# A change to a kernel

A Trainium2 kernel in raw Bass. Each change is traced through the code before it is run; then its result is given, and at the end why.

## The inputs

From the reference program:

~~~python
kernel_name = 'mk_gnn_preln_d4_gnn_r64_a2ced2'
~~~

The reference program's inputs, by name, type and shape:

~~~text
x: float32 [100000, 64]
src: int32 [50000]
dst: int32 [50000]
edge_attr_32: float32 [50000, 32]
edge_type_8: int32 [50000]
edge_weight1: float32 [50000, 1]
L0_gnn_W: float32 [64, 64]
L0_gnn_b: float32 [64]
L1_gnn_weight: float32 [8, 64, 64]
L2_gnn_q1_w: float32 [64, 64]
L2_gnn_q1_b: float32 [64]
L2_gnn_k1_w: float32 [64, 64]
L2_gnn_k1_b: float32 [64]
L2_gnn_v1_w: float32 [64, 64]
L2_gnn_v1_b: float32 [64]
L2_gnn_e1_w: float32 [32, 64]
L2_gnn_s1_w: float32 [64, 64]
L2_gnn_s1_b: float32 [64]
L2_gnn_q2_w: float32 [64, 64]
L2_gnn_q2_b: float32 [64]
L2_gnn_k2_w: float32 [64, 64]
L2_gnn_k2_b: float32 [64]
L2_gnn_v2_w: float32 [64, 64]
L2_gnn_v2_b: float32 [64]
L2_gnn_e2_w: float32 [32, 64]
L2_gnn_s2_w: float32 [64, 64]
L2_gnn_s2_b: float32 [64]
L2_gnn_skip_w: float32 [128, 64]
L2_gnn_skip_b: float32 [64]
L3_gnn_W1: float32 [64, 32]
L3_gnn_b1: float32 [32]
L3_gnn_W2: float32 [32, 64]
L3_gnn_b2: float32 [64]
~~~

## The kernel

This version passes the check below. Parts that the changes do not touch are left out, as marked.

~~~python
import numpy as np
import concourse.bass as bass
from concourse import mybir
from contextlib import ExitStack
fp32 = mybir.dt.float32
i32 = mybir.dt.int32
bf16 = mybir.dt.bfloat16
fp16 = mybir.dt.float16
ALU = mybir.AluOpType
ACT = mybir.ActivationFunctionType
AXX = mybir.AxisListType.X
P = 128
D = 64
DE = 32
MID = 32
# ... lines 16 to 18 left out
J = 16
CHUNK = P * J
STEPS = 49
NP = STEPS * CHUNK
LASTP = (N - (STEPS - 1) * CHUNK) // J
B = 8
T = STEPS * B
SPARE = 2 * B * P
SLOTS = 4
FULL = E // T
REST = E - FULL * T
COLS = STEPS * J
# ... lines 31 to 33 left out
assert (N - (STEPS - 1) * CHUNK) % J == 0 and FULL == P - 1 and NP >= N
class Batch:
    def __init__(self, number, slot, nth):
        self.number, self.slot, self.nth = number, slot, nth
def pipeline(eng, *stages, slots=2, oldest_first=False, order=None):
    if order is None:
        order = [(d, stage) for d, stage in enumerate(stages) if stage is not None]
        if oldest_first:
            order.reverse()
    deepest = max(d for d, _ in order)
    def peeled(c):
        for d, stage in order:
            if 0 <= c - d < STEPS:
                stage(Batch(c - d, (c - d) % slots, (c - d) // slots + 1))
    lead = -(-deepest // slots) * slots
    end = STEPS // slots * slots
    for c in range(lead):
        peeled(c)
    with eng.Fori(lead // slots, end // slots) as i:
        for k in range(slots):
            for d, stage in order:
                stage(Batch(i * slots + (k - d), (k - d) % slots, i + ((k - d) // slots + 1)))
    for c in range(end, STEPS + deepest):
        peeled(c)
def nothing(b):
# ... lines 59 to 97 left out
def once_past(eng, sem, b, back):
    if not (isinstance(b.number, int) and b.number < back):
        eng.wait_ge(sem, b.number - (back - 1))
# ... lines 101 to 108 left out
def build(nc, a, out):
    with ExitStack() as ctx:
# ... lines 111 to 130 left out
        g.ident = keep("ident", [P, P])
# ... lines 132 to 142 left out
        g.norm = keep("norm", [P, T])
# ... lines 144 to 189 left out
def setup(nc, g, a):
    w = g.w
    with Room(nc, g, "setup") as r:
# ... lines 193 to 196 left out
        before, after = r.sb("before", [P, P]), r.sb("after", [P, P])
# ... lines 198 to 201 left out
        with nc.Block() as block:
            @block.vector
            def _(dve):
# ... lines 205 to 209 left out
                nc.vector.memset(g.norm[:, :], 0.0)
# ... lines 211 to 230 left out
                link(nc.vector.tensor_scalar(diag[:, 0, :], g.ident[:, :], g.dst_f[:, 0:1], None, ALU.mult))
                nc.vector.tensor_scalar(diag[:, 1, :], g.ident[:, :], g.dst_f[:, T - 1:T], None, ALU.mult).then_inc(dve_diag, 1)
# ... lines 233 to 256 left out
            def _(pool):
# ... lines 258 to 262 left out
                nc.gpsimd.affine_select(out=g.ident[:, :], in_=g.zeros[:, 0:P], compare_op=ALU.not_equal, fill=1.0,
# ... lines 264 to 271 left out
            def _(sp):
# ... lines 273 to 277 left out
                edge_load(sp, g.norm, a["edge_weight1"].rearrange("e o -> (e o)"), loaded)
# ... lines 279 to 314 left out
def degrees(nc, g):
    with Room(nc, g, "deg") as r:
# ... lines 317 to 324 left out
        link_s, ready, hot, used, counted, root, rooted = (r.sem(n) for n in ("link", "ready", "hot", "used", "counted", "root", "rooted"))
        HALVES = ((0, 512), (512, COLS))
        with nc.Block() as block:
# ... lines 328 to 332 left out
            def _(dve):
                link = Link(dve, link_s)
                link(nc.vector.memset(blank[:, :], 0.0))
                for k, index in enumerate((g.src_f, g.dst_f)):
# ... lines 337 to 355 left out
                pipeline(dve, one_hot)
                dve.wait_ge(counted, 1)
                for k, to in enumerate((g.dis, g.dinv)):
                    link(nc.vector.tensor_scalar(to[:, :], counts[k][:, 0:COLS], 1.0, None, ALU.add))
                    link(nc.vector.reciprocal(to[:, :], to[:, :]))
                nc.vector.sem_inc(root, 1)
            @block.tensor
            def _(pe):
# ... lines 364 to 376 left out
                pipeline(pe, count)
# ... lines 378 to 382 left out
            def _(act):
                act.wait_ge(root, 1)
                nc.scalar.activation(g.dis[:, :], g.dis[:, :], ACT.Sqrt)
                nc.scalar.activation(g.dinv[:, :], g.dinv[:, :], ACT.Sqrt).then_inc(rooted, 1)
                act.wait_ge(rooted, 1)
def transpose_pairs(nc, to, src, ident, n):
    for k in range(n):
        last = nc.tensor.transpose(to[:, k * P:(k + 1) * P], src[:, k * P:(k + 1) * P], ident[:, :])
    return last
def times(nc, to, left, weight, n, start=True, stop=True):
    wide = weight.shape[1]
    for k in range(n):
        last = nc.tensor.matmul(to[:, k * wide:(k + 1) * wide], left[:, k * P:(k + 1) * P], weight[:, :],
                                start=start, stop=stop, skip_group_check=not (start and stop))
    return last
# ... lines 398 to 401 left out
def diffusion_dense(nc, g, a):
    W = J * D
    with Room(nc, g, "dd") as r:
# ... lines 405 to 412 left out
        x_free, o_free, link_s, squared, centred, summed, rooted, normed, turned, evac, product, h_made, mixed, relued, scaled, ready, cleared, lo_made, blended = (r.sem(n) for n in (
            "x_free", "o_free", "link", "squared", "centred", "summed", "rooted", "normed", "turned", "evac", "product", "h_made", "mixed", "relued", "scaled", "ready", "cleared", "lo_made", "blended"))
        with nc.Block() as block:
            @block.sync
            def _(sp):
                sp.sem_inc(x_free, SLOTS)
                view = a["x"]
                def load(b):
                    sp.wait_ge(x_free, b.number + 1)
                    if isinstance(b.number, int) and b.number == STEPS - 1:
                        sp.dma_start(x[b.slot][LASTP:P, :], g.zeros[LASTP:P, :]).then_inc(cleared, 16)
                        sp.wait_ge(cleared, 16)
                        sp.dma_start(x[b.slot][0:LASTP, :], view[(STEPS - 1) * CHUNK:N, :].rearrange("(p j) d -> p (j d)", j=J)).then_inc(x_in[b.slot], 16)
                    else:
                        whole = view[0:(STEPS - 1) * CHUNK, :].rearrange("(c p j) d -> c p (j d)", p=P, j=J)
                        sp.dma_start(x[b.slot][:, :], whole[b.number]).then_inc(x_in[b.slot], 16)
                pipeline(sp, load, slots=SLOTS)
            @block.vector
            def _(dve):
                link = Link(dve, link_s)
                def centre(b):
                    s = b.slot
                    link.restart()
                    dve.wait_ge(x_in[s], 16 * b.nth)
                    mean_off(nc, link, x[s][:, :], cen[s][:, :], sums[:, s, :], J).then_inc(centred, 1)
# ... lines 438 to 441 left out
                def scale(b):
                    s = b.slot
                    dve.wait_ge(rooted, b.number + 1)
                    link(nc.vector.reciprocal(sd[:, s, :], sd[:, s, :]))
                    nc.vector.tensor_tensor(grouped(cen[s][:, :], D), grouped(cen[s][:, :], D), spread(sd[:, s, :], D), ALU.mult).then_inc(normed, 1)
# ... lines 447 to 461 left out
                pipeline(dve, order=[(4, finish), (1, variance), (2, scale), (3, close), (0, centre)], slots=SLOTS)
            @block.scalar
            def _(act):
                def norm(b):
                    s = b.slot
                    act.wait_ge(centred, b.number + 1)
                    if not (isinstance(b.number, int) and b.number < 2):
                        act.wait_ge(summed, b.number - 1)
                    nc.scalar.activation(sq[s % 2][:, :], cen[s][:, :], ACT.Square).then_inc(squared, 1)
                def root(b):
                    s = b.slot
                    act.wait_ge(summed, b.number + 1)
                    nc.scalar.activation(sd[:, s, :], sd[:, s, :], ACT.Sqrt, bias=g.eps[:, :], scale=1.0 / D).then_inc(rooted, 1)
                def turn(b):
                    s = b.slot
                    act.wait_ge(turned, b.number + 1)
                    nc.scalar.activation(hT[s % 2][:, :], psT[s % 2][:, :], ACT.Relu).then_inc(evac, 1)
                def positive(b):
                    act.wait_ge(h_made, b.number + 1)
                    nc.scalar.activation(rl[b.slot % 2][:, :], h0[b.slot % 2][:, :], ACT.Relu, scale=1.5).then_inc(relued, 1)
# ... lines 482 to 487 left out
                def landed(b):
# ... lines 489 to 491 left out
                pipeline(act, order=[(1, norm), (1, root), (2, turn), (3, positive), (4, store), (5, landed)], slots=SLOTS)
            @block.tensor
            def _(pe):
                def turn(b):
                    s = b.slot
                    pe.wait_ge(normed, b.number + 1)
                    transpose_pairs(nc, psT[s % 2], cen[s], g.ident, J // 2).then_inc(turned, 1)
                    pe.wait_ge(evac, b.number + 1)
                    pe.wait_ge(scaled, b.number + 1)
                    times(nc, psH[s % 2], hT[s % 2], g.w["w0"], J // 2).then_inc(product, 1)
                pipeline(pe, turn, slots=SLOTS)
            @block.gpsimd
            def _(pool):
# ... lines 505 to 516 left out
                pipeline(pool, mix, slots=SLOTS)
# ... lines 518 to 527 left out
def diffusion_edges(nc, g):
    W = B * D
    with Room(nc, g, "de") as r:
# ... lines 531 to 544 left out
        with nc.Block() as block:
            @block.gpsimd
            def _(pool):
# ... lines 548 to 550 left out
                def fetch(b):
# ... lines 552 to 557 left out
                def both(f, d):
                    for t in range(B):
# ... lines 560 to 563 left out
                        if d is not None:
                            s = d.slot
                            if not (isinstance(d.number, int) and d.number == 0 and t < 2):
# ... lines 567 to 569 left out
                for c in (0, 1):
                    fetch(Batch(c, c, 1))
                    both(Batch(c, c, 1), None)
                with pool.Fori(1, STEPS // 2) as i:
                    for k in range(2):
                        f, d = Batch(i * 2 + k, k, i + 1), Batch(i * 2 + k - 2, k, i)
                        add(d)
                        fetch(f)
                        both(f, d)
                last, d = Batch(STEPS - 1, 0, STEPS // 2 + 1), Batch(STEPS - 3, 0, STEPS // 2)
                add(d)
                fetch(last)
                both(last, d)
                for d in (Batch(STEPS - 2, 1, 0), Batch(STEPS - 1, 0, 0)):
# ... lines 584 to 588 left out
            def _(dve):
                link = Link(dve, link_s)
                dve.wait_ge(mask, 1)
                def equal(b):
                    s = b.slot
                    src = g.src_f[:, bass.ds(b.number * B, B)]
                    nc.vector.tensor_tensor(diag[:, :, :], each_group(g.ident[:, :], B), spread(src, P), ALU.mult).then_inc(dve_diag, 1)
# ... lines 596 to 602 left out
                    if not (isinstance(b.number, int) and b.number < 2):
# ... lines 604 to 614 left out
            def _(pe):
                def turn(b):
                    pe.wait_ge(dve_diag, b.number + 1)
                    for h in range(2):
                        last = nc.tensor.matmul(ps_src[:, h * 512:(h + 1) * 512], g.ones[:, :],
                                                diag[:, :, :].rearrange("p b q -> p (b q)")[:, h * 512:(h + 1) * 512], start=True, stop=True)
                    last.then_inc(src_rows, 1)
# ... lines 622 to 631 left out
                pipeline(pe, turn, merge)
def pipeline_from_two(eng, *stages):
    first, second = stages
    def at(c, k=None):
        return Batch(c, c % 2, c // 2 + 1)
# ... lines 637 to 639 left out
    with eng.Fori(1, STEPS // 2) as i:
        first(Batch(i * 2, 0, i + 1))
        second(Batch(i * 2 - 1, 1, i))
        first(Batch(i * 2 + 1, 1, i + 1))
        second(Batch(i * 2, 0, i + 1))
    first(at(STEPS - 1))
    second(at(STEPS - 2))
    second(at(STEPS - 1))
def diffusion_close(nc, g):
    W = J * D
    with Room(nc, g, "dc") as r:
# ... lines 651 to 654 left out
        with nc.Block() as block:
            @block.sync
            def _(sp):
# ... lines 658 to 662 left out
                pipeline(sp, load, slots=SLOTS)
            @block.vector
            def _(dve):
# ... lines 666 to 673 left out
                pipeline(dve, close, slots=SLOTS)
            @block.scalar
            def _(act):
# ... lines 677 to 681 left out
                def landed(b):
                    act.wait_ge(stored[b.slot], 32 * b.nth)
                    act.sem_inc(free, 1)
                pipeline(act, store, None, landed, slots=SLOTS, oldest_first=True)
# ... lines 686 to 689 left out
        before = tot[slot][:, (t - 1) * width:t * width] if t else tot[1 - slot][:, (B - 1) * width:B * width]
        ins = nc.vector.scalar_tensor_tensor(tot[slot][:, t * width:(t + 1) * width], before,
                                             g.goes_on[:, bass.ds(b.number * B + t, 1)],
                                             msg[:, t * width:(t + 1) * width], ALU.mult, ALU.add)
        if t < B - 1:
            link(ins)
    return ins
def seam(nc, g, r, agg, tot, width):
    carried = r.sb("seam_carried", [P, width])
    ps = r.ps("seam_ps", [P, width])
    product, summed, put = (r.sem("seam_" + n) for n in ("product", "summed", "put"))
    with nc.Block() as block:
        @block.tensor
        def _(pe):
            nc.tensor.matmul(ps[:, :], g.seam_sum[:, :], tot[:, (B - 1) * width:B * width], start=True, stop=True).then_inc(product, 1)
        @block.gpsimd
        def _(pool):
            pool.wait_ge(summed, 1)
            add_rows(nc, carried, agg, g.seam_to, put, groups=1)
            pool.wait_ge(put, 16)
        @block.vector
        def _(dve):
            dve.wait_ge(product, 1)
            nc.vector.tensor_copy(carried[:, :], ps[:, :]).then_inc(summed, 1)
def relation_edges(nc, g):
    W = B * D
    with Room(nc, g, "re") as r:
        rows, hT, tot, cen = ([r.sb(f"{n}{k}", [P, W]) for k in range(2)] for n in ("rows", "hT", "tot", "cen"))
        take, put = ([r.sb(f"{n}{k}", [P, B], i32) for k in range(2)] for n in ("take", "put"))
        sq, msg = (r.sb(n, [P, W]) for n in ("sq", "msg"))
        sums, sd = r.sb("sums", [P, B]), r.sb("sd", [P, B])
        rel = r.sb("rel", [P, RELS])
        coef = r.sb("coef", [P, B, RELS])
        picked = [r.sb(f"picked{k}", [P, RELS * D]) for k in range(2)]
        psT = r.ps("psT", [P, W])
        psR = [r.ps(f"psR{k}", [P, RELS * D]) for k in range(4)]
        got, stored = ([r.sem(f"{n}{k}") for k in range(2)] for n in ("got", "stored"))
        free, sum_free, link_s, relno, staged, staged_put, centred, squared, summed, rooted, normed, turned, evac, product, read, reduced, ready = (r.sem(n) for n in (
            "free", "sum_free", "link", "relno", "staged", "staged_put", "centred", "squared", "summed", "rooted", "normed", "turned", "evac", "product", "read", "reduced", "ready"))
        with nc.Block() as block:
            @block.gpsimd
            def _(pool):
                nc.gpsimd.iota(rel[:, :], pattern=[[1, RELS]], base=0, channel_multiplier=0,
                               allow_small_or_imprecise_dtypes=True).then_inc(relno, 1)
                pool.sem_inc(free, 2)
                pool.sem_inc(sum_free, 2)
                def fetch(b):
                    s = b.slot
                    held(pool, free, b.number + 1, g.passed)
                    nc.gpsimd.tensor_copy(take[s][:, :], g.src_rows[:, bass.ds(b.number * B, B)]).then_inc(staged, 1)
                    held(pool, staged, b.number + 1, g.passed)
                    gather(nc, rows[s], g.x1, take[s], got[s])
                def send(b):
                    s = b.slot
                    held(pool, ready, b.number + 1, g.passed)
                    nc.gpsimd.tensor_copy(put[s][:, :], g.last_rows[:, bass.ds(b.number * B, B)]).then_inc(staged_put, 1)
                    held(pool, staged_put, b.number + 1, g.passed)
                    add_rows(nc, tot[s], g.x2, put[s], stored[s])
# ... lines 748 to 766 stand in the diff
                    link(nc.vector.reciprocal(sd[:, :], sd[:, :]))
                    nc.vector.tensor_tensor(grouped(cen[s][:, :], D), grouped(cen[s][:, :], D), spread(sd[:, :], D), ALU.mult).then_inc(normed, 1)
                def pick(b):
                    s = b.slot
                    at = bass.ds(b.number * B, B)
                    link(nc.vector.tensor_tensor(coef[:, :, :], each_group(rel[:, :], B), spread(g.etype_f[:, at], RELS), ALU.is_equal))
                    link(nc.vector.tensor_tensor(coef[:, :, :], coef[:, :, :], spread(g.norm[:, at], RELS), ALU.mult))
                    def own(t):
                        dve.wait_ge(product, b.number * B + t + 1)
                        if t >= 2:
                            dve.wait_ge(reduced, b.number * B + (t - 1))
                        nc.vector.tensor_tensor(grouped(picked[t % 2][:, :], D), grouped(psR[t % 4][:, :], D),
                                                spread(coef[:, t, :], D), ALU.mult).then_inc(read, 1)
                    own(0)
                    for t in range(B):
                        if t + 1 < B:
                            own(t + 1)
                        dve.wait_ge(read, b.number * B + t + 1)
                        nc.vector.tensor_reduce(msg[:, t * D:(t + 1) * D], picked[t % 2][:, :].rearrange("p (r o) -> p o r", r=RELS), AXX, ALU.add).then_inc(reduced, 1)
                    dve.wait_ge(reduced, b.number * B + B)
# ... lines 787 to 803 stand in the diff
                    pe.wait_ge(normed, b.number + 1)
                    transpose_pairs(nc, psT, cen[b.slot], g.ident, B // 2).then_inc(turned, 1)
                def relate(b):
                    s = b.slot
                    pe.wait_ge(evac, b.number + 1)
                    for t in range(B):
                        if not (isinstance(b.number, int) and b.number == 0 and t < 4):
                            pe.wait_ge(read, b.number * B + (t - 3))
# ... lines 812 to 823 stand in the diff
        scores = r.sb("scores", [P, T])
        values = r.sb("values", [P, T * D])
        attention_scores(nc, g, name, nodes, normalise, weights, biases, dense, scores, values)
        segment_softmax(nc, g, name, scores)
        attention_sums(nc, g, name, acc, scores, values)
def attention_scores(nc, g, name, nodes, normalise, weights, biases, dense, scores, values):
    W = B * D
    C = J * D
    wq, wk, wv, we = (g.w[n] for n in weights)
    bq, bk, bv = (g.w[n] for n in biases)
    pieces = [(h, n) for n in range(len(dense)) for h in range(2)]
    M = len(pieces)
    with Room(nc, g, name + "s") as r:
        ends = [r.sb(f"ends{k}", [P, C]) for k in range(SLOTS)]
        xd = [r.sb(f"xd{k}", [P, C]) for k in range(2)]
        ea = [r.sb(f"ea{k}", [P, B * DE]) for k in range(2)]
        outs = [[r.sb(f"out{n}{k}", [P, C]) for k in range(2)] for n in range(len(dense))]
        take_s, take_d = ([r.sb(f"{n}{k}", [P, B], i32) for k in range(SLOTS)] for n in ("take_s", "take_d"))
        hsT, hdT, eaT, xT = ([r.sb(f"{n}{k}", [P, w]) for k in range(2)] for n, w in (("hsT", W), ("hdT", W), ("eaT", B * DE), ("xT", C)))
        q, k_ = r.sb("q", [P, W]), r.sb("k", [P, W])
        if normalise:
            sq = [r.sb(f"sq{k}", [P, C]) for k in range(2)]
            sums, sd = r.sb("sums", [P, 2, J]), [r.sb(f"sd{k}", [P, 2, J]) for k in range(2)]
        psS, psD, psE, psQ, psK, psV, psX, psY = (r.ps(n, [P, 512]) for n in ("psS", "psD", "psE", "psQ", "psK", "psV", "psX", "psY"))
        got, ea_in, stored = ([r.sem(f"{n}{k}") for k in range(SLOTS)] for n in ("got", "ea_in", "stored"))
        (o_free, staged, link_s, centred, squared, summed, rooted, normed, turned, evac, turned_h, evac_h, product, used,
         piece, piece_read) = (r.sem(n) for n in (
             "o_free", "staged", "link", "centred", "squared", "summed", "rooted", "normed", "turned", "evac",
             "turned_h", "evac_h", "product", "used", "piece", "piece_read"))
        with nc.Block() as block:
            @block.gpsimd
            def _(pool):
                def fetch(b):
                    s = b.slot
                    if not (isinstance(b.number, int) and b.number < SLOTS):
                        held(pool, turned_h, b.number - (SLOTS - 1), g.passed)
                    nc.gpsimd.tensor_copy(take_s[s][:, :], g.src_rows[:, bass.ds(b.number * B, B)])
                    nc.gpsimd.tensor_copy(take_d[s][:, :], g.dst_rows[:, bass.ds(b.number * B, B)]).then_inc(staged, 1)
                    held(pool, staged, b.number + 1, g.passed)
                    gather(nc, ends[s][:, 0:W], nodes, take_s[s], got[s])
                    gather(nc, ends[s][:, W:C], nodes, take_d[s], got[s])
                pipeline(pool, order=[(0, fetch), (SLOTS, nothing)], slots=SLOTS)
            @block.sync
            def _(sp):
                rows = g.attr.rearrange("(p c t) d -> c p (t d)", p=P, t=B)
                sp.sem_inc(o_free, 2)
                def load(b):
                    once_past(sp, turned_h, b, 2)
                    sp.dma_start(ea[b.slot % 2][:, :], rows[b.number]).then_inc(ea_in[b.slot], 16)
                    sp.dma_start(xd[b.slot % 2][:, :], chunk_of(nodes, b.number)).then_inc(ea_in[b.slot], 16)
                def store(b):
                    sp.wait_ge(piece_read, b.number * M + M)
                    for n, (_, _, to) in enumerate(dense):
                        sp.dma_start(chunk_of(to, b.number), outs[n][b.slot % 2][:, :]).then_inc(stored[b.slot], 16)
                def landed(b):
                    sp.wait_ge(stored[b.slot], 16 * len(dense) * b.nth)
                    sp.sem_inc(o_free, 1)
                pipeline(sp, order=[(0, load), (3, store), (4, landed)], slots=SLOTS)
            def inputs_ready(eng, b):
                eng.wait_ge(got[b.slot], 16 * 2 * B * b.nth)
                eng.wait_ge(ea_in[b.slot], 32 * b.nth)
            @block.tensor
            def _(pe):
                def turn(b):
                    s = b.slot
                    if normalise:
                        pe.wait_ge(normed, b.number + 1)
                    inputs_ready(pe, b)
                    e, x = ends[s], xd[s % 2]
                    once_past(pe, evac_h, b, 1)
                    transpose_pairs(nc, psS, e[:, 0:W], g.ident, B // 2)
# ... lines 895 to 902 stand in the diff
                    once_past(pe, used, b, 1)
                    times(nc, psQ, hdT[s % 2], wq, B // 2)
                    for to, w in ((psK, wk), (psV, wv)):
                        for h in range(2):
                            nc.tensor.matmul(to[:, h * 256:(h + 1) * 256], eaT[s % 2][:, h * P:(h + 1) * P], we[:, :], start=True, stop=False,
                                             skip_group_check=True)
                            for k in range(2):
                                j = 2 * h + k
# ... lines 911 to 924 stand in the diff
                    for e, x in enumerate((ends[b.slot], xd[b.slot % 2])):
                        act.wait_ge(centred, b.number * 2 + (e + 1))
                        once_past(act, rooted, b, 1)
                        nc.scalar.activation(sq[e][:, :], x[:, :], ACT.Square).then_inc(squared, 1)
                def root(b):
                    act.wait_ge(summed, b.number * 2 + 2)
                    nc.scalar.activation(sd[b.slot % 2][:, :, :], sd[b.slot % 2][:, :, :], ACT.Sqrt, bias=g.eps[:, :], scale=1.0 / D).then_inc(rooted, 1)
                def turn(b):
                    s = b.slot
                    act.wait_ge(turned, b.number + 1)
                    once_past(act, product, b, 2)
                    nc.scalar.activation(hsT[s % 2][:, :], psS[:, :], ACT.Relu)
                    nc.scalar.activation(hdT[s % 2][:, :], psD[:, :], ACT.Relu)
                    nc.scalar.activation(eaT[s % 2][:, :], psE[:, 0:B * DE], ACT.Copy)
                    if not (isinstance(b.number, int) and b.number < 2):
                        act.wait_ge(piece, (b.number - 1) * M)
                    nc.scalar.activation(xT[s % 2][:, 0:W], psX[:, :], ACT.Relu).then_inc(evac, 1)
                    act.wait_ge(turned_h, b.number + 1)
                    nc.scalar.activation(xT[s % 2][:, W:C], psX[:, :], ACT.Relu).then_inc(evac_h, 1)
                if normalise:
                    pipeline(act, order=[(1, root), (1, turn), (0, square), (4, nothing)], slots=SLOTS)
                else:
                    pipeline(act, order=[(1, turn), (4, nothing)], slots=SLOTS)
            @block.vector
            def _(dve):
                link = Link(dve, link_s)
                def centre(b):
                    s = b.slot
                    inputs_ready(dve, b)
                    for e, x in enumerate((ends[s], xd[s % 2])):
                        mean_off(nc, link, x[:, :], x[:, :], sums[:, e, :], J).then_inc(centred, 1)
                def variance(b):
                    for e in range(2):
                        dve.wait_ge(squared, b.number * 2 + (e + 1))
                        nc.vector.tensor_reduce(sd[b.slot % 2][:, e, :], grouped(sq[e][:, :], D), AXX, ALU.add).then_inc(summed, 1)
                def scale(b):
                    s = b.slot
                    root = sd[s % 2]
                    dve.wait_ge(rooted, b.number + 1)
                    link(nc.vector.reciprocal(root[:, :, :], root[:, :, :]))
                    for e, x in enumerate((ends[s], xd[s % 2])):
                        last = nc.vector.tensor_tensor(grouped(x[:, :], D), grouped(x[:, :], D), spread(root[:, e, :], D), ALU.mult)
                    last.then_inc(normed, 1)
                def score(b):
                    s = b.slot
                    dve.wait_ge(product, b.number + 1)
                    nc.vector.tensor_tensor(grouped(q[:, :], D), grouped(psQ[:, :], D), each_group(bq[:, :], B), ALU.add)
                    nc.vector.tensor_tensor(grouped(values[:, bass.ds(b.number * W, W)], D), grouped(psV[:, :], D), each_group(bv[:, :], B), ALU.add)
                    nc.vector.tensor_tensor(grouped(k_[:, :], D), grouped(psK[:, :], D), each_group(bk[:, :], B), ALU.add).then_inc(used, 1)
                    dve.wait_ge(used, b.number + 1)
                    link(nc.vector.tensor_tensor(q[:, :], q[:, :], k_[:, :], ALU.mult))
                    link(nc.vector.tensor_reduce(scores[:, bass.ds(b.number * B, B)], grouped(q[:, :], D), AXX, ALU.add))
                    link.restart()
                def take(b):
                    s = b.slot % 2
                    dve.wait_ge(o_free, b.number + 1)
                    for m, (h, n) in enumerate(pieces):
                        dve.wait_ge(piece, b.number * M + (m + 1))
                        nc.vector.tensor_tensor(grouped(outs[n][s][:, h * W:(h + 1) * W], D), grouped(psY[:, :], D),
                                                each_group(g.w[dense[n][1]][:, :], B), ALU.add).then_inc(piece_read, 1)
                if normalise:
                    pipeline(dve, order=[(1, variance), (1, scale), (2, score), (0, centre), (2, take)], slots=SLOTS)
                else:
                    pipeline(dve, order=[(2, score), (2, take)], slots=SLOTS)
def segment_softmax(nc, g, name, scores):
    with Room(nc, g, name + "m") as r:
# ... lines 991 to 1001 left out
        with nc.Block() as block:
# ... lines 1003 to 1008 left out
            def _(act):
                act.wait_ge(shifted, 1)
                nc.scalar.activation(scores[:, :], scores[:, :], ACT.Exp, scale=0.125).then_inc(exped, 1)
            @block.vector
            def _(dve):
# ... lines 1014 to 1023 left out
                for k, m in enumerate((g.first_first, g.first_last, g.last_first, g.last_last)):
                    link(v.tensor_copy(masks[:, k // 2, k % 2, :], m[:, :]))
                def ends_of(a, z, n):
                    link(v.tensor_scalar(diag[:, 0, :], g.ident[:, :], a, None, ALU.mult))
                    v.tensor_scalar(diag[:, 1, :], g.ident[:, :], z, None, ALU.mult).then_inc(spread_s, 1)
# ... lines 1029 to 1033 left out
                for k, near in enumerate((near_first, near_last)):
# ... lines 1035 to 1037 left out
                for k, at in enumerate((at_first, at_last)):
# ... lines 1039 to 1047 left out
                for k, near in enumerate((near_first, near_last)):
                    link(v.tensor_tensor(near[:, :, :], masks[:, k, :, :], rows, ALU.mult))
                    link(v.tensor_reduce(both[:, k:k + 1], near[:, :, :].rearrange("p a q -> p (a q)"), AXX, ALU.add))
                for k, at in enumerate((at_first, at_last)):
# ... lines 1052 to 1054 left out
def attention_sums(nc, g, name, agg, alpha, values):
    W = B * D
    with Room(nc, g, name + "w") as r:
# ... lines 1058 to 1062 left out
        with nc.Block() as block:
            @block.vector
            def _(dve):
# ... lines 1066 to 1075 left out
                pipeline(dve, add)
# ... lines 1077 to 1080 left out
        seam(nc, g, r, agg, tot[(STEPS - 1) % 2], D)
def scatter_pipeline(nc, pool, g, tot, put, agg, ready, staged, stored, sum_free):
    def send(b):
# ... lines 1084 to 1088 left out
    def landed(b):
        held(pool, stored[b.slot], 16 * B * b.nth, g.passed)
        pool.sem_inc(sum_free, 1)
    pipeline(pool, send, landed)
def skip_dense(nc, g):
    W = J * D
    with Room(nc, g, "sk") as r:
# ... lines 1096 to 1102 left out
        names = ("free", "link", "turned2", "evac2", "made2", "mixed", "added", "centred", "squared",
                 "summed", "rooted", "normed", "turned3", "evac3", "made3", "ready", "o_free")
        (free, link_s, turned2, evac2, made2, mixed, added, centred, squared,
         summed, rooted, normed, turned3, evac3, made3, ready, o_free) = (r.sem(n) for n in names)
        with nc.Block() as block:
            @block.sync
            def _(sp):
# ... lines 1110 to 1115 left out
                pipeline(sp, load, slots=SLOTS)
            @block.tensor
            def _(pe):
                def skip(b):
                    s = b.slot
                    pe.wait_ge(x_in[s], 48 * b.nth)
                    once_past(pe, evac2, b, 1)
                    transpose_pairs(nc, psA, g2[s], g.ident, J // 2).then_inc(turned2, 1)
                def mix(b):
                    pe.wait_ge(evac2, b.number + 1)
                    once_past(pe, mixed, b, 1)
                    times(nc, psB, g2T[b.slot % 2], g.w["skip_b"], J // 2).then_inc(made2, 1)
                def narrow(b):
                    s = b.slot
                    pe.wait_ge(normed, b.number + 1)
                    once_past(pe, evac3, b, 1)
                    transpose_pairs(nc, psT, cen[s % 2], g.ident, J // 2).then_inc(turned3, 1)
                def project(b):
                    s = b.slot
                    pe.wait_ge(evac3, b.number + 1)
                    once_past(pe, ready, b, 2)
                    times(nc, psO[s % 2], hT[s % 2], g.w["gcn1"], J // 2).then_inc(made3, 1)
                pipeline(pe, order=[(0, skip), (3, narrow), (3, project), (0, mix)], slots=SLOTS)
            @block.scalar
            def _(act):
# ... lines 1141 to 1144 left out
                def square(b):
                    s = b.slot
                    act.wait_ge(centred, b.number + 1)
                    once_past(act, summed, b, 2)
                    nc.scalar.activation(sq[s % 2][:, :], cen[s % 2][:, :], ACT.Square).then_inc(squared, 1)
                def root(b):
                    s = b.slot
                    act.wait_ge(summed, b.number + 1)
                    nc.scalar.activation(sd[:, s, :], sd[:, s, :], ACT.Sqrt, bias=g.eps[:, :], scale=1.0 / D).then_inc(rooted, 1)
                def out3(b):
                    s = b.slot
                    act.wait_ge(turned3, b.number + 1)
                    once_past(act, made3, b, 2)
                    nc.scalar.activation(hT[s % 2][:, :], psT[:, :], ACT.Relu).then_inc(evac3, 1)
                pipeline(act, order=[(2, square), (0, out2), (3, out3), (2, root)], slots=SLOTS)
            @block.vector
            def _(dve):
                link = Link(dve, link_s)
                def add(b):
# ... lines 1164 to 1170 left out
                    once_past(dve, turned3, b, 2)
# ... lines 1172 to 1176 left out
                def scale(b):
                    s = b.slot
                    dve.wait_ge(rooted, b.number + 1)
                    link(nc.vector.reciprocal(sd[:, s, :], sd[:, s, :]))
                    nc.vector.tensor_tensor(grouped(cen[s % 2][:, :], D), grouped(cen[s % 2][:, :], D), spread(sd[:, s, :], D), ALU.mult).then_inc(normed, 1)
# ... lines 1182 to 1187 left out
                pipeline(dve, order=[(3, scale), (2, variance), (4, close), (1, add)], slots=SLOTS)
            @block.gpsimd
            def _(pool):
# ... lines 1191 to 1202 left out
                def landed(b):
                    held(pool, o_stored[b.slot], 32 * b.nth, g.passed)
                    pool.sem_inc(o_free, 1)
                pipeline(pool, order=[(2, store_x), (4, store), (3, landed_x), (6, landed)], slots=SLOTS)
def gcn_edges(nc, g, name, nodes, agg):
    W = B * MID
    with Room(nc, g, name) as r:
# ... lines 1210 to 1214 left out
        with nc.Block() as block:
            @block.gpsimd
            def _(pool):
                pool.sem_inc(free, 2)
                pool.sem_inc(sum_free, 2)
                def fetch(b):
# ... lines 1221 to 1225 left out
                def send(b):
# ... lines 1227 to 1231 left out
                def landed(b):
                    held(pool, stored[b.slot], 16 * B * b.nth, g.passed)
                    pool.sem_inc(sum_free, 1)
                pipeline(pool, fetch, send, landed)
            @block.vector
            def _(dve):
# ... lines 1238 to 1247 left out
                pipeline(dve, add)
        seam(nc, g, r, agg, tot[(STEPS - 1) % 2], MID)
def gcn_middle(nc, g):
    W = J * MID
    with Room(nc, g, "gm") as r:
# ... lines 1253 to 1255 left out
        with nc.Block() as block:
            @block.sync
            def _(sp):
# ... lines 1259 to 1262 left out
                pipeline(sp, load, slots=SLOTS)
            @block.vector
            def _(dve):
# ... lines 1266 to 1275 left out
                pipeline(dve, close, slots=SLOTS)
            @block.scalar
            def _(act):
# ... lines 1279 to 1282 left out
                def landed(b):
                    act.wait_ge(stored[b.slot], 32 * b.nth)
                    act.sem_inc(free, 1)
                pipeline(act, store, None, landed, slots=SLOTS, oldest_first=True)
def gcn_close(nc, g, out):
    W = J * D
    M = J * MID
    with Room(nc, g, "gf") as r:
        x = [r.sb(f"x{k}", [P, W]) for k in range(SLOTS)]
        acc = [r.sb(f"acc{k}", [P, M]) for k in range(SLOTS)]
        uT = [r.sb(f"uT{k}", [P, M]) for k in range(2)]
        psT = [r.ps(f"psT{k}", [P, M]) for k in range(2)]
        psH = [r.ps(f"psH{k}", [P, W]) for k in range(2)]
        x_in, stored = ([r.sem(f"{n}{k}") for k in range(SLOTS)] for n in ("x_in", "stored"))
        free, biased, scaled, turned, evac, product, ready = (r.sem(n) for n in (
            "free", "biased", "scaled", "turned", "evac", "product", "ready"))
        with nc.Block() as block:
            @block.sync
            def _(sp):
# ... lines 1302 to 1306 left out
                pipeline(sp, load, slots=SLOTS)
            @block.vector
            def _(dve):
                def scale(b):
                    s = b.slot
                    dve.wait_ge(x_in[s], 32 * b.nth)
                    nc.vector.tensor_tensor(grouped(acc[s][:, :], MID), grouped(acc[s][:, :], MID),
                                            spread(g.dinv[:, bass.ds(b.number * J, J)], MID), ALU.mult).then_inc(scaled, 1)
# ... lines 1315 to 1319 left out
                pipeline(dve, scale, close, slots=SLOTS)
            @block.tensor
            def _(pe):
                def turn(b):
                    s = b.slot
                    pe.wait_ge(scaled, b.number + 1)
                    transpose_pairs(nc, psT[s % 2], acc[s], g.ident, J // 4).then_inc(turned, 1)
                    pe.wait_ge(evac, b.number + 1)
                    once_past(pe, ready, b, 2)
                    times(nc, psH[s % 2], uT[s % 2], g.w["gcn2"], J // 4).then_inc(product, 1)
                pipeline(pe, order=[(0, turn), (2, nothing)], slots=SLOTS)
            @block.scalar
            def _(act):
                def turn(b):
                    act.wait_ge(turned, b.number + 1)
                    nc.scalar.activation(uT[b.slot % 2][:, :], psT[b.slot % 2][:, :], ACT.Copy).then_inc(evac, 1)
                pipeline(act, turn, slots=SLOTS)
            @block.gpsimd
            def _(pool):
                whole = out[0:(STEPS - 1) * CHUNK, :].rearrange("(c p j) d -> c p (j d)", p=P, j=J)
# ... lines 1340 to 1343 left out
                def store(b):
                    held(pool, ready, b.number + 1, g.passed)
                    if isinstance(b.number, int) and b.number == STEPS - 1:
                        pool.dma_start(out[(STEPS - 1) * CHUNK:N, :].rearrange("(p j) d -> p (j d)", j=J), x[b.slot][0:LASTP, :]).then_inc(stored[b.slot], 16)
                    else:
                        pool.dma_start(whole[b.number], x[b.slot][:, :]).then_inc(stored[b.slot], 16)
                def landed(b):
                    held(pool, stored[b.slot], 16 * b.nth, g.passed)
                    pool.sem_inc(free, 1)
                pipeline(pool, bias, store, None, landed, slots=SLOTS, oldest_first=True)
# ... lines 1354 to 1374 left out
~~~

## The check

Each version is built for the chip and then run in the instruction-level simulator with its race detector on. The run must end, and the outputs must be finite and agree with the reference within bounds. A version can fail by a data race, a semaphore race, a deadlock, NaN or inf, wrong values, a read of memory that it has not written, or a refusal by the build. The simulator fills memory that was never written with NaN and refuses most reads of bytes that still belong to an earlier tile.

## Change 1, to the kernel above

~~~diff
--- before.py
+++ after.py
@@ -748,19 +748,22 @@
                 def landed(b):
                     held(pool, stored[b.slot], 16 * B * b.nth, g.passed)
                     pool.sem_inc(sum_free, 1)
-                pipeline(pool, fetch, None, send, landed)
+                pipeline(pool, order=[(0, fetch), (4, landed), (3, send)])
             @block.vector
             def _(dve):
                 link = Link(dve, link_s)
                 dve.wait_ge(relno, 1)
                 link(nc.vector.memset(tot[1][:, :], 0.0))
                 link.restart()
-                def norm(b):
+                def centre(b):
                     s = b.slot
                     dve.wait_ge(got[s], 16 * B * b.nth)
+                    once_past(dve, turned, b, 2)
                     mean_off(nc, link, rows[s][:, :], cen[s][:, :], sums[:, :], B).then_inc(centred, 1)
                     dve.wait_ge(centred, b.number + 1)
                     nc.vector.sem_inc(free, 1)
+                def scale(b):
+                    s = b.slot
                     dve.wait_ge(squared, b.number + 1)
                     nc.vector.tensor_reduce(sd[:, :], grouped(sq[:, :], D), AXX, ALU.add).then_inc(summed, 1)
                     dve.wait_ge(rooted, b.number + 1)
@@ -787,17 +790,20 @@
                     dve.wait_ge(sum_free, b.number + 1)
                     running_sums(nc, link, tot, s, msg, g, b, D).then_inc(ready, 1)
                     dve.wait_ge(ready, b.number + 1)
-                pipeline(dve, norm, pick)
+                pipeline(dve, order=[(1, scale), (2, pick), (0, centre), (4, nothing)])
             @block.scalar
             def _(act):
-                def norm(b):
+                def square(b):
                     act.wait_ge(centred, b.number + 1)
+                    once_past(act, rooted, b, 1)
                     nc.scalar.activation(sq[:, :], cen[b.slot][:, :], ACT.Square).then_inc(squared, 1)
+                def root(b):
                     act.wait_ge(summed, b.number + 1)
                     nc.scalar.activation(sd[:, :], sd[:, :], ACT.Sqrt, bias=g.eps[:, :], scale=1.0 / D).then_inc(rooted, 1)
+                def turn(b):
                     act.wait_ge(turned, b.number + 1)
                     nc.scalar.activation(hT[b.slot][:, :], psT[:, :], ACT.Relu).then_inc(evac, 1)
-                pipeline(act, norm)
+                pipeline(act, order=[(1, root), (1, turn), (0, square)])
             @block.tensor
             def _(pe):
                 def turn(b):
@@ -812,12 +818,7 @@
                         h = (t % 2) * D
                         nc.tensor.matmul(psR[t % 4][:, :], hT[s][h:h + D, (t // 2) * P:(t // 2 + 1) * P],
                                          g.w["rel"][h:h + D, :], start=True, stop=True).then_inc(product, 1)
-                turn(Batch(0, 0, 1))
-                relate(Batch(0, 0, 1))
-                with pe.Fori(0, STEPS // 2) as i:
-                    for k in range(2):
-                        turn(Batch(i * 2 + (k + 1), (k + 1) % 2, None))
-                        relate(Batch(i * 2 + (k + 1), (k + 1) % 2, None))
+                pipeline(pe, order=[(2, relate), (1, turn), (4, nothing)])
         seam(nc, g, r, g.x2, tot[(STEPS - 1) % 2], D)
 def attention_edges(nc, g, name, nodes, normalise, weights, biases, dense, acc):
     with Room(nc, g, name) as r:
@@ -895,8 +896,9 @@
                     transpose_pairs(nc, psD, e[:, W:C], g.ident, B // 2)
                     transpose_pairs(nc, psE, ea[s % 2], g.ident, B // 4)
                     transpose_pairs(nc, psX, x[:, 0:W], g.ident, B // 2).then_inc(turned, 1)
+                def turn_rest(b):
                     pe.wait_ge(evac, b.number + 1)
-                    transpose_pairs(nc, psX, x[:, W:C], g.ident, B // 2).then_inc(turned_h, 1)
+                    transpose_pairs(nc, psX, xd[b.slot % 2][:, W:C], g.ident, B // 2).then_inc(turned_h, 1)
                 def project(b):
                     s = b.slot
                     pe.wait_ge(evac, b.number + 1)
@@ -911,14 +913,21 @@
                                 last = nc.tensor.matmul(to[:, j * P:(j + 1) * P], hsT[s % 2][:, j * P:(j + 1) * P], w[:, :], start=False, stop=(k == 1),
                                                         skip_group_check=True)
                     last.then_inc(product, 1)
-                def own(b):
-                    s = b.slot
-                    pe.wait_ge(evac_h, b.number + 1)
-                    for m, (h, n) in enumerate(pieces):
-                        if not (isinstance(b.number, int) and b.number == 0 and m == 0):
-                            pe.wait_ge(piece_read, b.number * M + m)
-                        times(nc, psY, xT[s % 2][:, h * W:(h + 1) * W], g.w[dense[n][0]], B // 2).then_inc(piece, 1)
-                pipeline(pe, order=[(2, project), (1, turn), (2, own)], slots=SLOTS)
+                def own(*some):
+                    def stage(b):
+                        s = b.slot
+                        pe.wait_ge(evac_h, b.number + 1)
+                        for m in some:
+                            h, n = pieces[m]
+                            if not (isinstance(b.number, int) and b.number == 0 and m == 0):
+                                pe.wait_ge(piece_read, b.number * M + m)
+                            times(nc, psY, xT[s % 2][:, h * W:(h + 1) * W], g.w[dense[n][0]], B // 2).then_inc(piece, 1)
+                    return stage
+                if M == 2:
+                    order = [(2, project), (1, turn), (1, turn_rest), (2, own(0, 1))]
+                else:
+                    order = [(2, project), (2, own(0)), (1, turn), (2, own(1)), (1, turn_rest), (2, own(2, 3))]
+                pipeline(pe, order=order, slots=SLOTS)
             @block.scalar
             def _(act):
                 def square(b):
~~~

### Trace

1. The diff by hunk.
- Relation pool: order becomes fetch (0), landed (4), send (3).
- Relation DVE: `norm` splits into `centre` (0) and `scale` (1). `pick` moves to 2. A new `once_past(dve, turned, b, 2)` guards `cen`.
- Relation ACT: `norm` splits into `square` (0), `root` (1) and `turn` (1), with a new wait on `rooted`. Touches `sq`, `sd`, `hT`, `psT`.
- Relation PE: the hand loop becomes `relate` (2), `turn` (1), `nothing` (4). Touches `psT`, `psR`, `hT`.
- Attention PE: `turn_rest` is cut out of `turn`; `own` is cut into pieces. For M other than 2 the order is project, own(0), turn, own(1), turn_rest, own(2, 3). Touches `psX`, `psY`, `xT`, `xd`.

2. Pipeline arithmetic, relation. With slots 2 and deepest 4, lead is 4, `Fori(2, 24)` covers trips 4 to 47, and trips 48 to 52 are peeled. `relate(0)` falls in trip 2, so it is an integer batch and the skip for `t < 4` applies. Without `(4, nothing)` it would be in the loop. `landed` in the loop has number 2i+k-4 and nth i-1; number 4 at i=4 gives nth 3 = 4//2+1. ACT has lead 2, and batches 0 and 1 of `square` are integers. `once_past(dve, turned, b, 2)` at b=2 waits for `turned` >= 1.

3. Does `centre(b)` overwrite `cen[s]` while batch b-2 still uses it? The old readers are ACT square(b-2), DVE scale(b-2) and PE turn(b-2). `turned >= b-1` says the transposes of batches 0 to b-2 are done. Those waited for `normed`, which follows `squared`. The new wait closes all three.

4. `rows` and `take`: fetch(b) waits for `free >= b+1`. The start value is 2, so centre(b-2) has passed; it waits for `got` and for its own `centred` before the increment. Batch 2 needs `free` 3, hence centre(0). The two `got` semaphores thus never carry two batches at once.

5. `sq` is single. square(b) on ACT comes after root(b-1), which waited for `summed >= b`, so the reduction of `sq` is finished. The new wait `rooted >= b` also holds the order within ACT.
`sd` is single too. scale(b) reduces into it, ACT takes the root after `summed`, and DVE waits `rooted >= b+1`, takes the reciprocal under `link`, and multiplies. The next writer is scale(b+1) on the same engine. In between, centre(b+1) waits for `centred` from an instruction issued after that multiply, on an engine that the Trainium skill's PSUM page calls strict FIFO. For middle trips `pick` waits as well.

6. `psT` is one bank. turn(b) on PE is in trip b+1, where relate(b-1) comes first with `pe.wait_ge(evac, b)`, so ACT has read batch b-1 out. At trip 1 there is only turn(0); at trip 2, relate(0) waits for `evac` 1 and then turn(1) writes. This order is what keeps the bank safe, and it is held.

7. `hT[s]`: ACT turn(b) overwrites what relate(b-2) read. It waits for `turned >= b+1`, and turn(b) is issued after relate(b-1). The Trainium skill's TensorE page says MATMULs start and complete in program order, so the increment on the last transpose of batch b implies the reads of relate(b-2) are over. `psR` keeps its wait of `read >= 8b+t-3`; at b=1, t=0 that is 5, i.e. t=4 of batch 0 has been read from bank 0.

8. `put` and `tot`: in trip b+3, landed(b-1) precedes send(b), so all earlier scatters are finished, tighter than before. pick(b) waits `sum_free >= b+1`; with 2 at the start this is landed(b-2). It writes `tot[s]` only then.

9. Can relation block? Take DVE trip c: scale(c-1), pick(c-2), centre(c).
- scale(c-1) needs square(c-1) in ACT trip c-1, behind ACT turn(c-2), which needs PE turn(c-2) in PE trip c-1, behind relate(c-3). That needs pick(c-3), in DVE trip c-1. All are earlier. The root it needs is first in ACT trip c.
- pick(c-2) needs relate(c-2), whose `evac` c-1 comes from ACT trip c-1. It needs landed(c-4) in pool trip c, behind fetch(c), which needs centre(c-2), and behind send(c-4) in trip c-1, which needs pick(c-4).
- centre(c) needs fetch(c) and turn(c-2).
Every edge goes back or to an already enabled stage. The tail works: relate(48) and pick(48) are in trip 50, send(48) in 51, landed(48) in 52.

10. `Link` and the starts of `mean_off` and `running_sums` are left out, so how the link count survives a loop is not visible. What shows is that trip 3 runs scale(2), pick(1), centre(3), the same order as a loop trip, so a count left by the peeled trips enters the body as the body itself leaves it. No mismatch follows from the printed lines.

11. Attention memory. turn_rest(b) waits for `evac >= b+1` before rewriting `psX`, and turn(b+1) waits for `evac_h >= b+1`. Between them only project and own run, on psQ, psK, psV and psY. turn_rest uses `xd[b.slot % 2]`, the same tile as `x`; load(b+2) waits `turned_h >= b+1`, now raised by turn_rest. `ends` is read before that increment too. `xT[s]` is rewritten by ACT turn(b+2) after `piece >= (b+1)*M`, i.e. all pieces of batch b. The number of increments per batch is still M for M of 2 or 4.

12. Is M always 2 or 4? `pieces` has two per entry of `dense`; the call sites are left out. The `else` names pieces 0 to 3, so two entries fit. Nothing printed shows another length.

13. Can own(1) ahead of turn_rest block? In PE trip c, own(1) of batch c-2 needs `piece_read >= (c-2)M+1`: take(c-2) at m=0, in DVE trip c, and behind centre(c) only where `normalise` is set. That centre(c) needs load(c), which needs `turned_h >= c-1`, i.e. turn_rest(c-2) in PE trip c-1. That is done. take(c-2) needs `o_free >= c-1`: landed(c-4) in SP trip c, behind load(c) and store(c-3), which needs take(c-3), from PE trip c-1's own(2, 3). Where `normalise` is set, before take, scale(c-1) needs root(c-1) in ACT trip c, after square(c-1) in trip c-1, after ACT turn(c-2) with `turned_h >= c-1`. That is again turn_rest(c-2). score(c-2) needs project(c-2), first in PE trip c. No cycle appears.

14. First and last there: slots 4, lead 4, `Fori(1, 12)`, peeled trips 48 to 50. Batch 0 skips its first `piece_read` wait as an integer in trip 2; own(1) waits for 1. At trip 50 project(48) and the owns run with `evac_h` 49 already reached. With M = 2 the order equals the old one: project, the two halves of turn, own.

15. Weighing. No fault was found. The riskiest new access is `centre(b)` writing `cen[s]` ahead of `scale` and `pick`, closed by `once_past(dve, turned, b, 2)`; next is `psT`, closed by `pe.wait_ge(evac, b.number + 1)` in `relate` placed before `turn`. What remains open is the unseen `Link` and the lengths of `dense`. The forecast is that the version passes.

Verdict before the run: it passes the check (chance of passing: 87 in 100).

### Result

The version passed the check.

## Why change 1 passed

A near version deadlocked:

~~~text
DeadlockException: Deadlock detected!
simulate(): machine quiescent with 11 timeline(s) still parked — deadlock:
  Core 0: DVE waits for an instruction of its own.
  The program has branches, so an instruction said to be still to come may never run.
  Core 0: DVE is stuck at I-3053 (TensorTensor, kernel.py:771): re_link (Sem173) is 3 and must be >= 6. DVE I-3051 (Reciprocal, kernel.py:770) adds 1 on each pass of its loop, and DVE is stuck in that loop at I-3053; 54 more instructions would add to it.
[cut]
~~~

From that version to this one:

~~~diff
--- before.py
+++ after.py
@@ -791,5 +791,5 @@
                     running_sums(nc, link, tot, s, msg, g, b, D).then_inc(ready, 1)
                     dve.wait_ge(ready, b.number + 1)
-                pipeline(dve, order=[(1, scale), (2, pick), (0, centre)])
+                pipeline(dve, order=[(1, scale), (2, pick), (0, centre), (4, nothing)])
             @block.scalar
             def _(act):
~~~

The easiest place to break is DVE's link count across the edge of its loop. In the near version the deepest stage is `pick` at 2, so `lead = -(-deepest // slots) * slots` gives 2. The last peeled trip then runs scale(0) and centre(1) with no pick, while every later pass enters the body from a trip that had one.

`(4, nothing)` raises the lead to 4. Trips 2 and 3 are peeled, and trip 3 runs scale(2), pick(1), centre(3), the body's own stages in the body's own order. The count that the body is traced with then equals the one each pass leaves behind.

The near run shows the mismatch. DVE sat at the multiply after `link(nc.vector.reciprocal(sd[:, :], sd[:, :]))` with `re_link (Sem173) is 3 and must be >= 6`, on a semaphore that, by the message, only later instructions of DVE itself would have raised.

`Link` and `mean_off` are left out. Likely, two links per `centre` and a restart inside `pick` give 2 + 1 + 2 + 1 = 6 on entry, but 2 + 1 = 3 on a repeat; the pass number is not in the message. The deciding rule comes from the code of `pipeline` and from the message. The simulator's pass settles nothing about the chip.

The trace in hindsight. The forecast was right. Step 10 decided it: trip 3 runs the same stages in the same order as a loop trip, so the link count closes on itself. Steps 10 and 12 rested on left-out lines, `Link` and the call sites that fix `dense`; the pass settles both doubts for the simulator. Step 2 tied `(4, nothing)` on PE to the integer batch 0 of `relate`, but the same entry on DVE was not singled out as what makes step 10 true. Step 15 ranked `cen` and `psT` as the riskiest places, whereas the near version broke at the link count.

To carry over. When stages of a peeled loop are split or reordered around a counter fixed while tracing, check that the last peeled trip leaves the same count as each pass of the loop body, so that the first pass and every later one start from the same count; here trip 3 does, running the same stages in the same order as the body.
